# A change to a kernel

A Trainium2 kernel in raw Bass for eight cores. Each change is traced through the code before it is run; then its result is given, and at the end why.

## The inputs

From the reference program:

~~~python
kernel_name = 'mk_seq_postln_d1_jaxref_1024_0dbc5d'
def setup_inputs(seed: int = 0):
    np.random.seed(seed)
    _w = jnp.asarray
    def _L0_attn_setup():
        import jax, jax.numpy as jnp
        import numpy as np
        B, L, D, H = (4, 4096, 1024, 16)
        HD = D // H
        SCALE = 1.0 / np.sqrt(HD)
        key = jax.random.key(seed)
        ks = jax.random.split(key, 6)
        x = jax.random.normal(ks[0], (B, L, D), dtype=jnp.float32)
        Wqkv_w = jax.random.normal(ks[1], (3 * D, D), dtype=jnp.float32) * (1.0 / np.sqrt(D))
        Wqkv_b = jax.random.normal(ks[2], (3 * D,), dtype=jnp.float32) * 0.02
        out_w = jax.random.normal(ks[3], (D, D), dtype=jnp.float32) * (1.0 / np.sqrt(D))
        out_b = jax.random.normal(ks[4], (D,), dtype=jnp.float32) * 0.02
        gamma_raw = jax.random.uniform(ks[5], (H,), dtype=jnp.float32, minval=0.0, maxval=2.0)
        return {'x': x, 'Wqkv_w': Wqkv_w, 'Wqkv_b': Wqkv_b, 'out_w': out_w, 'out_b': out_b, 'gamma_raw': gamma_raw}
    _L0_attn_in = _L0_attn_setup()
    def _L0_ffn_setup():
        import jax, jax.numpy as jnp
        import numpy as np
        D_IN, D_HID = (1024, 4096)
        def _ternary(key, shape):
            return jax.random.randint(key, shape, -1, 2).astype(jnp.float32)
        def _tlin(x, w, s):
            return jnp.einsum('bsi,oi->bso', x, w) * s
        key = jax.random.key(seed)
        ks = jax.random.split(key, 12)
        inv = lambda fan: 1.0 / np.sqrt(fan).astype(np.float32)
        return {'x': jax.random.normal(ks[0], (4, 2048, D_IN), dtype=jnp.float32), 'w1_w': _ternary(ks[1], (D_HID, D_IN)), 'w1_s': jax.random.uniform(ks[2], (D_HID,), dtype=jnp.float32) * inv(D_IN), 'w2_w': _ternary(ks[3], (D_HID, D_IN)), 'w2_s': jax.random.uniform(ks[4], (D_HID,), dtype=jnp.float32) * inv(D_IN), 'h1_w': _ternary(ks[5], (D_HID, D_HID)), 'h1_s': jax.random.uniform(ks[6], (D_HID,), dtype=jnp.float32) * inv(D_HID), 'h2_w': _ternary(ks[7], (D_HID, D_HID)), 'h2_s': jax.random.uniform(ks[8], (D_HID,), dtype=jnp.float32) * inv(D_HID), 'w3_w': _ternary(ks[9], (D_IN, D_HID)), 'w3_s': jax.random.uniform(ks[10], (D_IN,), dtype=jnp.float32) * inv(D_HID)}
    _L0_ffn_in = _L0_ffn_setup()
    _d = {
        "L0_attn_x": _L0_attn_in["x"],
        "L0_attn_Wqkv_w": _L0_attn_in["Wqkv_w"],
        "L0_attn_Wqkv_b": _L0_attn_in["Wqkv_b"],
        "L0_attn_out_w": _L0_attn_in["out_w"],
        "L0_attn_out_b": _L0_attn_in["out_b"],
        "L0_attn_gamma_raw": _L0_attn_in["gamma_raw"],
        "L0_ffn_w1_w": _L0_ffn_in["w1_w"],
        "L0_ffn_w1_s": _L0_ffn_in["w1_s"],
        "L0_ffn_w2_w": _L0_ffn_in["w2_w"],
        "L0_ffn_w2_s": _L0_ffn_in["w2_s"],
        "L0_ffn_h1_w": _L0_ffn_in["h1_w"],
        "L0_ffn_h1_s": _L0_ffn_in["h1_s"],
        "L0_ffn_h2_w": _L0_ffn_in["h2_w"],
        "L0_ffn_h2_s": _L0_ffn_in["h2_s"],
        "L0_ffn_w3_w": _L0_ffn_in["w3_w"],
        "L0_ffn_w3_s": _L0_ffn_in["w3_s"],
    }
    _x0 = _d["L0_attn_x"]
    _d["L0_attn_x"] = jax.random.normal(jax.random.fold_in(jax.random.key(seed), 1), (8, 2048, 1024), dtype=_x0.dtype)
    del _x0
    return _d
~~~

## The kernel

This version passes the check below. Parts that the changes do not touch are left out, as marked.

~~~python
import numpy as np
from contextlib import ExitStack
import concourse.bass as bass
import concourse.mybir as mybir
from concourse.bass_utils import run_bass_kernel_spmd
F32 = mybir.dt.float32
BF16 = mybir.dt.bfloat16
AF = mybir.ActivationFunctionType
ALU = mybir.AluOpType
D = 1024
T = 2048
H = 16
TW = 512
NW = T // TW
NCORE = 8
NCH = T // 128
CF = {}
_o = 0
for _n, _w in (("qkb", 16), ("outb", 8), ("s1", 32), ("s2", 32), ("s1h", 32), ("s2h", 32), ("s3", 8),
               ("gam", 16), ("l0125", 1), ("eps", 1), ("emat", 128), ("tri", 128), ("t1m", 128), ("cvr", 64)):
    CF[_n] = (_o, _w)
    _o += _w
NCF = _o
LEAD = (0, 1, 1, 0)
FILLS = [[(2, 1, 2, 1)] * 4,
# ... lines 26 to 28 left out
PRE = 24
PRE_BANK = (3, 4, 7, 0, 1, 2, 5, 6)
def q_tiles(w):
    return [("qk", w, ot) for ot in range(8)]
def k_tiles(w):
    return [("qk", w, ot) for ot in range(8, 16)]
def v_tiles(w):
    return [("v", w, i) for i in range(8)]
def u_tiles(tb):
    return [("u", tb, ot, th, wi) for i in range(16) for ot in (i, i + 16) for th in range(2) for wi in range(2)]
B22, B11, T1, T4, T3, T7, T6 = range(7)
GROUPS = [("h1", m) for m in range(16)] + [("h2", m) for m in range(16)] + [("w3", m) for m in range(4)]
NG = len(GROUPS)
PLACE = {("h1", 0): (0, 1, 2, 3, 4, 5, 6), ("h2", 0): (7, 8, 2, 3, 4, 0, 1), ("w3", 0): (5, 6, 2, 3, 4, 7, 8),
         ("h1", 1): (2, 3, 4, 5, 6, 7, 8), ("h2", 1): (0, 1, 4, 5, 6, 2, 3), ("w3", 1): (7, 8, 4, 5, 6, 0, 1)}
ROWS_AT = {0: 0, 1: 2}
PLAIN = (16, 32)
NEXT = {"h1": "h2", "h2": "w3"}
def prod(tb, g, k=0):
    return tb * (NG * 7 + 2) + g * 7 + sum(x < g for x in PLAIN) + k
def seven(tb, g):
    return tb * (NG - 2) + g - sum(x < g for x in PLAIN)
PAIR_A = {0: ((2, 7), (3, 8), (1, 9)), 1: ((8, 7), (9, 2), (1, 3))}
ROUND = (0, 4, 5, 6)
def unit_of(tb, g, role):
    if role in ("A11", "A12", "A21"):
        if g == 0 and role == "A21":
            return 10
        return PAIR_A[tb][("A11", "A12", "A21").index(role)][g % 2]
    if g == 0 and role == "A22":
        return 11
    return ROUND[(g + ("A22", "S5", "S2", "S1").index(role)) % 4]
# ... lines 61 to 75 left out
    after = len(tiles)
# ... lines 77 to 84 left out
def panel_of(tile):
    tb, ot = tile[1:3]
    return tb * 32 + 2 * (ot % 16) + ot // 16
def build():
    nc = bass.Bass("TRN2", target_bir_lowering=False)
    def din(name, shape, dtype=F32):
        return nc.dram_tensor(name, list(shape), dtype, kind="ExternalInput").ap()
# ... lines 92 to 101 left out
    yT = nc.dram_tensor("yT", [D, T], F32, kind="ExternalOutput").ap()
    x1d = nc.dram_tensor("x1d", [128, 16384], BF16, kind="Internal").ap()
    spd = nc.dram_tensor("spd", [4, 128, 15, 1024], BF16, kind="Internal").ap()
    TILES, STEP0, AFTER, ENDS = tile_order()
    NT = len(TILES)
    AT = {t: d for d, t in enumerate(TILES)}
    RING = (6, 7, 0, 1, 2, 3, 4, 5)
    def bank_of(d):
        if d < PRE:
            return PRE_BANK[d % 8]
        if d < AFTER:
            return d % 3
        if d < ENDS[0]:
            return RING[(d - ENDS[0]) % 8]
        if d < ENDS[1]:
            return RING[(d - ENDS[0]) % 8]
        return RING[d - ENDS[1]]
    BANK = [bank_of(d) for d in range(NT)]
    USE = []
    seen = [0] * 8
    UEND = []
# ... lines 123 to 127 left out
    PFIRST, PLAST = {}, {}
# ... lines 129 to 132 left out
    PAIRS = [d for d in range(NT) if TILES[d][0] == "u" and TILES[d][4] == 1]
    PAIRNO = {d: j for j, d in enumerate(PAIRS)}
    with ExitStack() as ctx:
        e = ctx.enter_context
        R = e(nc.sbuf_tensor("R", [128, 65536], BF16))
        X1T = e(nc.sbuf_tensor("X1T", [128, 16384], BF16))
        PB = e(nc.sbuf_tensor("PB", [128, 16384], BF16))
        MB = e(nc.sbuf_tensor("MB", [128, 512], F32))
        VR = e(nc.sbuf_tensor("VR", [128, 512], F32))
        RS = e(nc.sbuf_tensor("RS", [128, 512], F32))
        TP = e(nc.sbuf_tensor("TP", [128, 1024], BF16))
        TMPA = e(nc.sbuf_tensor("TMPA", [128, 1024], F32))
        CFS = e(nc.sbuf_tensor("CFS", [128, NCF], F32))
        CBS = e(nc.sbuf_tensor("CBS", [128, 256], BF16))
        GROW = e(nc.sbuf_tensor("GROW", [128, 16], F32))
        LOGG = e(nc.sbuf_tensor("LOGG", [128, 16], F32))
        GCC = e(nc.sbuf_tensor("GCC", [128, 16], F32))
        PS = [e(nc.psum_tensor(f"PS{i}", [128, 512], F32)) for i in range(8)]
        def sem(name):
            return e(nc.semaphore(name))
# ... lines 153 to 164 left out
        p_pr = sem("p_pr")
        v_s, v_c, v_tu, v_t, v_r, v_ac, v_q = (
            sem("v_s"), sem("v_c"), sem("v_tu"), sem("v_t"), sem("v_r"), sem("v_ac"), sem("v_q"))
        s_c, s_g, s_q = sem("s_c"), sem("s_g"), sem("s_q")
        p_dn, p_sc, p_tr, p_y, p_kv = sem("p_dn"), sem("p_sc"), sem("p_tr"), sem("p_y"), sem("p_kv")
        ev = [sem(f"ev{i}") for i in range(8)]
        v_tab, v_qt, v_m, v_kw, v_sg, v_st = (
            sem("v_tab"), sem("v_qt"), sem("v_m"), sem("v_kw"), sem("v_sg"), sem("v_st"))
        v_sq, v_mrs, v_ap, v_nrm = sem("v_sq"), sem("v_mrs"), sem("v_ap"), sem("v_nrm")
        s_gate, s_tab, s_y, s_sb, s_rb, s_ln, s_rs = (
            sem("s_gate"), sem("s_tab"), sem("s_y"), sem("s_sb"), sem("s_rb"), sem("s_ln"), sem("s_rs"))
        def cf(name, i=0, n=None):
            o, w = CF[name]
            return CFS[:, o + i: o + i + (w if n is None else n)]
        IDENT = CBS[:, 0:128]
        ONESM = CBS[:, 128:256]
# ... lines 181 to 183 left out
        KT = PS[7][:].bitcast(BF16)
        SC = (PS[3], PS[4])
        YB, KVB = PS[5], PS[6]
        def qw(w, c, t0=0, n=512):
            o = (w % 2) * 12288 + c * 512 + t0
            return R0a[:, o:o + n]
        def kw(w, c, t0=0, n=512):
            o = (w % 2) * 12288 + 4096 + c * 512 + t0
            return R0a[:, o:o + n]
        def vw(w, tt, i0, n):
            o = (w % 2) * 12288 + 8192 + tt * 1024 + i0
            return R0a[:, o:o + n]
        def qtil(c, i0=0, n=1024):
            o = 24576 + (c % 2) * 1024 + i0
            return R0a[:, o:o + n]
        KTW = R0a[:, 26624:27648]
        def amat(g, i0=0, n=1024):
            o = 27648 + g * 1024 + i0
            return R0a[:, o:o + n]
        def sbt(c):
            o = 29696 + (c % 2) * 512
            return R0a[:, o:o + 512]
        SF = R0f[:, 15360:15872]
        GC = R0f[:, 15872:16384]
        def yw(w, c=0, n=512):
            o = (w % 2) * 4096 + c * 512
            return R1a[:, o:o + n]
        def r1(oc, n=512):
            return R1f[:, 4096 + oc * 512: 4096 + oc * 512 + n]
        def w2(c, o, n):
            return R1a[:, 16384 + c * 1024 + o: 16384 + c * 1024 + o + n]
        def qkwt(ot, c):
            o = (ot // 8) * 8192 + c * 1024 + (ot % 8) * 128
            return PB[:, o:o + 128]
        MSK = R1f[:, 12288:14336]
        DQ = R1f[:, 14336:15360]
        WUP = R1f[:, 15360:16384]
        def xs(slot, c, n=512):
            o = slot * 4096 + c * 512
            return X1T[:, o:o + n]
        Rf = Ra.bitcast(F32)
        ONESF = CFS[:, CF["tri"][0]:CF["tri"][0] + 128]
        def place(p, i0, n):
            if p < 7:
                return Ra[:, 0:57344].rearrange("p (i q) -> p i q", q=3584)[:, i0:i0 + n, p * 512:p * 512 + 512]
            return X1T[:, (p - 7) * 8192:(p - 6) * 8192].rearrange("p (i q) -> p i q", q=512)[:, i0:i0 + n, :]
        def opnd(kind, tb, o, i):
            p = PLACE[kind, tb][o]
            a = i * 3584 + p * 512
            return Ra[:, a:a + 512] if p < 7 else X1T[:, (p - 7) * 8192 + i * 512:(p - 7) * 8192 + i * 512 + 512]
        def unit(u, o=0, n=2048):
            if u < 8:
                return PB[:, u * 2048 + o:u * 2048 + o + n]
            return Ra[:, 57344 + (u - 8) * 2048 + o:57344 + (u - 8) * 2048 + o + n]
        def unit_f(u, j):
            a = 28672 + (u - 8) * 1024 + j * 512
            return Rf[:, a:a + 512]
        XU = (2, 3, 1, 0)
        def x1(tb, th, c):
            if tb == 0:
                return xs(th, c)
            q = th * 8 + c
            return unit(XU[q // 4], (q % 4) * 512, 512)
        def r2(n, oc):
            a = ((n % 2) * 8 + oc) * 1792 + ROWS_AT[(n - 4) // 2] * 256
            return Rf[:, a:a + 512]
        def ln_row(n, oc, m=512):
            return r1(oc, m) if n < 4 else r2(n, oc)
        def ln_b(n, oc, m=512):
            return xs(n, oc, m)
        def ln_q(n, oc, m=512):
            return yw(n, oc, m)
        def mean_of(n):
            return MB[:] if n < 4 else (unit_f(8, 0), unit_f(9, 1))[n % 2]
        def var_of(n):
            return VR[:] if n < 4 else (unit_f(8, 1), unit_f(10, 0))[n % 2]
        def rstd_of(n):
            return RS[:] if n < 4 else (unit_f(9, 0), unit_f(10, 1))[n % 2]
        ACC = (VR[:], RS[:])
        ACCQ = (unit_f(11, 0), unit_f(11, 1))
        SQ = TP[:].bitcast(F32)
        TB12, TB21 = TP[:, 0:512], TP[:, 512:1024]
        EB, CB, MC = TMPA[:, 0:512], TMPA[:, 512:1024], MB[:]
        def staged(g):
            return TP[:] if g == 0 else unit(10 + g % 2, 0, 1024)
        def banks(G):
            return [PS[3 * (G % 2) + i][:] for i in range(3)]
        def gh(tb, g):
            return tb * 32 + g
        def ln_src(n, oc):
            return AT[("op", n, oc)]
        def tmpa(j):
            return TMPA[:, (j % 2) * 512:(j % 2) * 512 + 512]
        def evac(d):
            return ev[BANK[d]], USE[d] + 1
# ... lines 279 to 283 left out
        block = e(nc.Block())
        @block.sync
        def _(q):
            q.dma_start(out=CFS[:], in_=cfp).then_inc(d_cf, 16)
            q.dma_start(out=CBS[:], in_=cbp).then_inc(d_cb, 16)
            q.wait_ge(d_xv[3], 32)
            q.dma_start(out=TMPA[:], in_=vb).then_inc(d_vb, 16)
            q.wait_ge(p_dn, PRE)
            for w in range(NW):
                for oc in range(8):
                    if w > 0:
                        q.wait_ge(v_nrm, 8 * (w - 1) + oc + 1)
                    q.dma_start(out=r1(oc), in_=xTr[:, oc, w * TW:(w + 1) * TW]).then_inc(d_xr, 16)
            for w in range(NW):
                q.wait_ge(v_nrm, 8 * (w + 1))
                q.dma_start(out=x1d[:, w * 4096:(w + 1) * 4096], in_=X1T[:, w * 4096:(w + 1) * 4096]).then_inc(d_xs, 16)
            def store_rows(n):
                for oc in range(8):
                    q.wait_ge(v_nrm, 8 * n + oc + 1)
                    q.dma_start(out=yTr[:, oc, (n - 4) * TW:(n - 3) * TW], in_=ln_row(n, oc)).then_inc(d_out, 16)
            q.wait_ge(d_xs, 64)
            for tb in range(2):
                for li, kind in enumerate(("h1", "h2")):
                    k = 2 * tb + li
                    for m in range(15):
                        q.wait_ge(s_g, 4 * gh(tb, 16 * li + m) + 2)
                        q.dma_start(out=spd[k, :, m, :], in_=staged(16 * li + m)).then_inc(d_sp[m % 2], 16)
                    q.wait_ge(d_sp[0], 16 * 8 * (k + 1))
                    q.wait_ge(d_sp[1], 16 * 7 * (k + 1))
                    for j, o in enumerate((T7, T6)):
                        q.wait_ge(p_pr, prod(tb, 16 * li + 15, j + 1))
                        q.dma_start(out=place(PLACE[NEXT[kind], tb][o], 0, 15),
                                    in_=spd[k, :, :, j * 512:(j + 1) * 512]).then_inc(d_rl[j], 16)
                for m in range(4):
                    if m > 0:
                        q.wait_ge(v_r, 16 * tb + 4 * m)
                    q.dma_start(out=unit(10).rearrange("p (w c t) -> p w c t", w=2, c=2),
                                in_=x1r[:, 2 * tb:2 * tb + 2, m::4, :]).then_inc(d_res, 16)
                if tb == 0:
                    for i, u in enumerate(XU):
                        q.wait_ge(p_pr, prod(0, 35, 1 if i == 3 else 0))
                        q.dma_start(out=unit(u), in_=x1d[:, 8192 + i * 2048:8192 + (i + 1) * 2048]).then_inc(d_xu, 16)
                store_rows(4 + 2 * tb)
                store_rows(5 + 2 * tb)
            q.wait_ge(d_out, 16 * 32)
        @block.gpsimd
        def _(g):
            def load_x(w):
                g.dma_start(out=X1T[:, w * 4096:(w + 1) * 4096].rearrange("p (c t) -> p c t", c=8),
                            in_=xTr[:, :, w * TW:(w + 1) * TW]).then_inc(d_x[w], 16)
            def load_w2(src, done):
                g.dma_start(out=R1a[:, 16384:24576].rearrange("p (c o) -> p c o", c=8), in_=src).then_inc(done, 16)
            def panel(n):
                tb, j = n // 32, n % 32
                if j >= 4:
                    g.wait_ge(p_dn, PLAST[n - 4] + 1)
                elif tb == 0:
                    g.wait_ge(p_dn, AT[("qk", 3, 15)] + 1)
                else:
                    g.wait_ge(p_pr, prod(0, 35, 2 + j))
                g.dma_start(out=unit(4 + n % 4), in_=w12[j // 2 + 16 * (j % 2)]).then_inc(d_wt[n % 4], 16)
            def block_of(kind, m, role):
                src, step = {"h1": (h1p, 16), "h2": (h2p, 16), "w3": (w3p, 4)}[kind]
                return src[m + (step if role[1] == "2" else 0)][:, 0:2048] if role[2] == "1" else \
                    src[m + (step if role[1] == "2" else 0)][:, 2048:4096]
            def load_block(tb, i, role):
                kind, m = GROUPS[i]
                g.dma_start(out=unit(unit_of(tb, i, role)), in_=block_of(kind, m, role)).then_inc(d_a[role][i % 2], 16)
            wv = wTr[:, :, 2048:3072]
            for c in range(8):
                g.dma_start(out=xs(0, c), in_=xTr[:, c, 0:TW]).then_inc(d_xv[c], 16)
                g.dma_start(out=w2(c, 0, 1024), in_=wv[:, c, :]).then_inc(d_xv[c], 16)
            for i, done in ((0, d_q), (1, d_k)):
                for j in range(4):
                    o = i * 8192 + j * 2048
                    g.dma_start(out=PB[:, o:o + 2048].rearrange("p (c o) -> p c o", c=2),
                                in_=wTr[:, 2 * j:2 * j + 2, i * 1024:(i + 1) * 1024]).then_inc(done[j], 16)
            for j in range(2):
                g.dma_start(out=X1T[:, 4096 + j * 2048:4096 + (j + 1) * 2048].rearrange("p (c t) -> p c t", c=4),
                            in_=xTr[:, 4 * j:4 * j + 4, TW:2 * TW]).then_inc(d_x1[j], 16)
            load_x(2)
            g.wait_ge(p_dn, AT[("v", 1, 7)] + 1)
            load_w2(outTr, d_ow)
            load_x(3)
            for w in (2, 3):
                g.wait_ge(p_dn, AT[("op", w - 2, 7)] + 1)
                load_w2(wv, d_vw)
                g.wait_ge(p_dn, AT[("v", w, 7)] + 1)
                load_w2(outTr, d_ow)
            for tb in range(2):
                for j in range(32):
                    if j == 24:
                        if tb == 0:
                            g.wait_ge(v_m, 2 * NCH)
                            g.wait_ge(v_qt, NCH)
                            g.wait_ge(v_kw, NCH)
                        else:
                            g.wait_ge(v_nrm, 48)
                        for role in ("A11", "A12", "A21", "A22"):
                            load_block(tb, 0, role)
                    panel(tb * 32 + j)
                g.wait_ge(p_dn, ENDS[tb])
                for role in ("A11", "A12", "A21"):
                    load_block(tb, 1, role)
                for i in range(1, NG):
                    if i > 1:
                        g.wait_ge(p_pr, prod(tb, i - 1))
                        for role in ("A11", "A12", "A21"):
                            load_block(tb, i, role)
                    g.wait_ge(p_pr, prod(tb, i - 1, 1))
                    load_block(tb, i, "A22")
        @block.tensor
        def _(t):
            def dense(d):
                tl = TILES[d]
                kind = tl[0]
                if kind == "u" and PFIRST[panel_of(tl)] == d:
                    k = panel_of(tl)
                    t.wait_ge(d_wt[k % 4], 16 * (k // 4 + 1))
                if ENDS[0] <= d < ENDS[0] + 8 and BANK[d] < 6:
                    t.wait_ge(v_r, 12 if BANK[d] < 3 else 16)
# ... lines 405 to 416 left out
                    w, tt, ih = tl[1], tl[2] // 2, tl[2] % 2
                    if tl[2] == 0 and w >= 2:
                        t.wait_ge(d_vw, 16 * (w - 1))
                    for c in range(8):
                        if tl[2] == 0 and w == 1 and c % 4 == 0:
                            t.wait_ge(d_x1[c // 4], 16)
                        mm = t.matmul(bank, xs(w, c)[:, tt * 128:tt * 128 + 128], w2(c, ih * 512, 512),
                                      start=(c == 0), stop=(c == 7))
                elif kind == "op":
                    w, oc = tl[1], tl[2]
                    if oc == 0:
                        t.wait_ge(s_y, 8 * (w + 1))
                        if w < 3:
                            t.wait_ge(d_ow, 16 * (w + 1))
                    for c in range(8):
                        mm = t.matmul(bank, w2(c, oc * 128, 128), yw(w, c), start=(c == 0), stop=(c == 7))
                elif kind in ("lm", "lq") and tl[1] >= 4:
                    n = tl[1]
                    t.wait_ge(v_ac if kind == "lm" else v_q, 14 * ((n - 4) // 2) + 13 + n % 2)
                    mm = t.matmul(bank, ONESF, (ACC if kind == "lm" else ACCQ)[n % 2], start=True, stop=True)
                elif kind in ("lm", "lq"):
                    n = tl[1]
                    t.wait_ge(s_rb, 8 * n + 8)
                    for c in range(8):
                        mm = t.matmul(bank, ONESM, ln_b(n, c) if kind == "lm" else ln_q(n, c),
                                      start=(c == 0), stop=(c == 7))
                else:
                    tb, ot, th, wi = tl[1:]
                    if tb == 0 and ot == 0 and th == 0 and wi == 0:
                        t.wait_ge(v_nrm, 16)
                    if tb == 1 and ot == 0 and th == 0 and wi == 0:
                        t.wait_ge(d_xu, 64)
                    k = panel_of(tl)
                    for c in range(8):
                        mm = t.matmul(bank, unit(4 + k % 4, wi * 1024 + c * 128, 128), x1(tb, th, c),
                                      start=(c == 0), stop=(c == 7))
                mm.then_inc(p_dn, 1)
            def scores(c, g):
                w, cl = c // 4, c % 4
                if 2 * c + g > 0:
                    t.wait_ge(v_m, 2 * c + g)
                for i in range(4):
                    for p0 in (0, 64):
                        mm = t.matmul(SC[p0 // 64][:, i * 128:i * 128 + 128],
                                      kw(w, 4 * g + i, cl * 128, 128)[p0:p0 + 64, :],
                                      qw(w, 4 * g + i, cl * 128, 128)[p0:p0 + 64, :],
                                      start=True, stop=True, tile_position=(p0, 0))
                mm.then_inc(p_sc, 1)
            def ktrans(c):
                if c == 0:
                    t.wait_ge(d_cb, 16)
                    for i in range(4, 8):
                        t.wait_ge(*evac(AT[("qk", 0, 8 + i)]))
                else:
                    t.wait_ge(v_kw, c)
                for pr in range(8):
                    mm = t.transpose(KT[:, pr * 128:pr * 128 + 128], kw(c // 4, pr, (c % 4) * 128, 128), IDENT)
                mm.then_inc(p_tr, 1)
            def yout(c, g):
                w, cl = c // 4, c % 4
                t.wait_ge(v_m, 2 * c + g + 1)
                t.wait_ge(v_qt, c + 1)
                if g == 0:
                    t.wait_ge(s_sb, c + 1)
                if 2 * c + g > 0:
                    t.wait_ge(s_y, 2 * c + g)
                for i in range(4):
                    pr = 4 * g + i
                    for p0 in (0, 64):
                        t.matmul(YB[p0:p0 + 64, i * 128:i * 128 + 128], sbt(c)[p0:p0 + 64, pr * 64:pr * 64 + 64],
                                 qtil(c, pr * 128, 128)[p0:p0 + 64, :], start=True, stop=False, tile_position=(p0, p0))
                    for p0 in (0, 64):
                        mm = t.matmul(YB[p0:p0 + 64, i * 128:i * 128 + 128], vw(w, cl, pr * 128 + p0, 64),
                                      amat(g, (p0 // 64 * 4 + i) * 128, 128), start=False, stop=True,
                                      tile_position=(0, p0))
                mm.then_inc(p_y, 1)
            def kvout(c):
                w, cl = c // 4, c % 4
                t.wait_ge(v_kw, c + 1)
                if c > 0:
                    t.wait_ge(v_st, c)
                for pr in range(8):
                    for p0 in (0, 64):
                        mm = t.matmul(KVB[p0:p0 + 64, pr * 64:pr * 64 + 64], KTW[:, pr * 128 + p0:pr * 128 + p0 + 64],
                                      vw(w, cl, pr * 128 + p0, 64), start=True, stop=True, tile_position=(0, p0))
                mm.then_inc(p_kv, 1)
            def first_round(r):
                for c in range(8):
                    if r == 0:
                        t.wait_ge(d_xv[c], 32)
                    elif c % 2 == 0:
                        t.wait_ge((d_q, d_k)[r - 1][c // 2], 16)
                    for i in range(8):
                        d = r * 8 + i
                        bank = PS[BANK[d]][:]
                        if c == 0 and r > 0:
                            t.wait_ge(ev[BANK[d]], USE[d])
                        if r == 0:
                            mm = t.matmul(bank, xs(0, c)[:, (i // 2) * 128:(i // 2) * 128 + 128],
                                          w2(c, (i % 2) * 512, 512), start=(c == 0), stop=(c == 7),
                                          skip_group_check=True)
                        else:
                            mm = t.matmul(bank, qkwt(r * 8 - 8 + i, c), xs(0, c), start=(c == 0), stop=(c == 7),
                                          skip_group_check=True)
                        if c == 7:
                            mm.then_inc(p_dn, 1)
            def banks_free(tb, g):
                if g < 2:
                    for i in range(3):
                        t.wait_ge(ev[3 * g + i], UEND[tb][3 * g + i])
                elif GROUPS[g - 2][0] == "w3":
                    t.wait_ge(v_r, 16 * tb + 4 * (g - 33))
                else:
                    t.wait_ge(s_g, 4 * (gh(tb, g) - 1))
            def products(tb, g):
                kind, m = GROUPS[g]
                n = seven(tb, g)
                Y, W, X = banks(g)
                banks_free(tb, g)
                for k, (bank, role, o) in enumerate(((Y, "S5", B22), (W, "S2", B11), (X, "S1", T1), (Y, "A22", T4),
                                                     (W, "A11", T3), (Y, "A12", T7), (W, "A21", T6))):
                    if k < 3:
                        t.wait_ge(v_s, 5 * n + k + 1)
                    elif k == 3:
                        t.wait_ge(v_c, 5 * n + 1)
                        t.wait_ge(d_a["A22"][g % 2], 16 * (18 * tb + g // 2 + 1))
                    elif k == 4:
                        t.wait_ge(d_a["A11"][g % 2], 16 * (18 * tb + g // 2 + 1))
                    elif k == 5:
                        t.wait_ge(v_c, 5 * n + 2)
                        t.wait_ge(v_s, 5 * n + 4)
                    else:
                        t.wait_ge(v_c, 5 * n + 3)
                        t.wait_ge(v_s, 5 * n + 5)
                    if g in (17, 33) and k >= 2:
                        t.wait_ge(v_t, 10 * tb + (5 if g == 33 else 0) + k - 1)
                    u = unit_of(tb, g, role)
                    for c in range(16):
                        if g == 0 and k == 0 and c in (0, 15):
                            t.wait_ge(v_tu, 16 * tb + 15 + c // 15)
                        mm = t.matmul(bank, unit(u, c * 128, 128), opnd(kind, tb, o, c), start=(c == 0 and k < 3),
                                      stop=(c == 15), skip_group_check=True)
                    mm.then_inc(p_pr, 1)
            def plain(tb, g):
                kind, m = GROUPS[g]
                hh = gh(tb, g)
                Y, W, X = banks(g)
                Z = PS[6][:]
                banks_free(tb, g)
                t.wait_ge(ev[6], UEND[tb][6])
                for role in ("A11", "A21", "A12", "A22"):
                    t.wait_ge(d_a[role][g % 2], 16 * (18 * tb + g // 2 + 1))
                for k, (bank, role, o) in enumerate(((Y, "A11", B11), (Z, "A21", B11), (X, "A12", B22), (W, "A22", B22),
                                                     (Y, "A12", T7), (Z, "A22", T7), (X, "A11", T6), (W, "A21", T6))):
                    u = unit_of(tb, g, role)
                    if k == 0:
                        t.wait_ge(s_g, 4 * (hh - 1))
                    elif k in (4, 6):
                        t.wait_ge(d_rl[k // 2 - 2], 16 * (2 * tb + g // 16))
                    for c in range(16):
                        if k == 0 and c == 15:
                            t.wait_ge(s_g, 4 * hh)
                        mm = t.matmul(bank, unit(u, c * 128, 128), opnd(kind, tb, o, c), start=(c == 0 and k < 4),
                                      stop=(c == 15), skip_group_check=True)
                    mm.then_inc(p_pr, 1)
            def group(tb, g):
                if g in PLAIN:
                    plain(tb, g)
                else:
                    products(tb, g)
            for r in range(3):
                first_round(r)
            for w in range(NW):
                d = STEP0[w]
                for d in range(d, d + LEAD[w]):
                    dense(d)
                d = STEP0[w] + LEAD[w]
                if w == 0:
                    for i in range(4):
                        t.wait_ge(*evac(AT[("qk", 0, 8 + i)]))
                else:
                    for i in (5, 6, 7):
                        t.wait_ge(*evac(AT[("qk", w, 8 + i)]))
                for cl in range(4):
                    c = 4 * w + cl
                    n0, n1, n2, n3 = FILLS[w][cl]
                    scores(c, 0)
                    ktrans(c)
# ... lines 605 to 616 left out
                    d += 1
            t.wait_ge(v_m, 2 * NCH)
            t.wait_ge(s_y, 2 * NCH)
            t.wait_ge(v_st, NCH)
# ... lines 621 to 632 left out
        def _(v):
# ... lines 634 to 689 left out
            def sum_s5(tb, g):
                v.wait_ge(d_a["A11"][g % 2], 16 * (18 * tb + g // 2 + 1))
                v.wait_ge(d_a["A12"][g % 2], 16 * (18 * tb + g // 2 + 1))
                if g > 0:
                    v.wait_ge(p_pr, prod(tb, g - 1, 2))
                v.tensor_tensor(unit(unit_of(tb, g, "S5")), unit(unit_of(tb, g, "A11")), unit(unit_of(tb, g, "A12")),
                                ALU.add).then_inc(v_s, 1)
            def sum_s2(tb, g):
                v.wait_ge(d_a["A21"][g % 2], 16 * (18 * tb + g // 2 + 1))
                v.wait_ge(d_a["A22"][g % 2], 16 * (18 * tb + g // 2 + 1))
                if g > 0:
                    v.wait_ge(p_pr, prod(tb, g - 1, 3))
                v.tensor_tensor(unit(unit_of(tb, g, "S2")), unit(unit_of(tb, g, "A21")), unit(unit_of(tb, g, "A22")),
                                ALU.add).then_inc(v_s, 1)
            def sum_s1(tb, g):
                if g > 0:
                    v.wait_ge(p_pr, prod(tb, g - 1, 6 if g - 1 in PLAIN else 4))
                v.tensor_tensor(unit(unit_of(tb, g, "S1")), unit(unit_of(tb, g, "A11")), unit(unit_of(tb, g, "A22")),
                                ALU.add).then_inc(v_s, 1)
            def differences(tb, g):
                a12, a21 = unit(unit_of(tb, g, "A12")), unit(unit_of(tb, g, "A21"))
                v.tensor_tensor(a12, unit(unit_of(tb, g, "A22")), a12, ALU.subtract).then_inc(v_s, 1)
                v.tensor_tensor(a21, unit(unit_of(tb, g, "A11")), a21, ALU.subtract).then_inc(v_s, 1)
            def sum_t1(tb, g):
                p = PLACE[GROUPS[g][0], tb]
                v.wait_ge(s_g, 4 * gh(tb, g))
                v.tensor_tensor(place(p[T1], 0, 8), place(p[B11], 0, 8), place(p[B22], 0, 8), ALU.add)
                v.tensor_tensor(place(p[T1], 8, 8), place(p[B11], 8, 8), place(p[B22], 8, 8), ALU.add).then_inc(v_t, 1)
            def diff_t4(tb, g):
                p = PLACE[GROUPS[g][0], tb]
                v.wait_ge(d_rl[0], 16 * (2 * tb + g // 16))
                v.tensor_tensor(place(p[T4], 0, 8), place(p[B11], 0, 8), place(p[T7], 0, 8), ALU.subtract)
                v.tensor_tensor(place(p[T4], 8, 8), place(p[B11], 8, 8), place(p[T7], 8, 8), ALU.subtract
                                ).then_inc(v_t, 1)
            def diff_t3(tb, g):
                p = PLACE[GROUPS[g][0], tb]
                v.wait_ge(d_rl[1], 16 * (2 * tb + g // 16))
                v.tensor_tensor(place(p[T3], 0, 8), place(p[B22], 0, 8), place(p[T6], 0, 8), ALU.subtract)
                v.tensor_tensor(place(p[T3], 8, 8), place(p[B22], 8, 8), place(p[T6], 8, 8), ALU.subtract
                                ).then_inc(v_t, 1)
            def sum_t7(tb, g):
                p = PLACE[GROUPS[g][0], tb]
                v.wait_ge(p_pr, prod(tb, g, 6))
                v.wait_ge(v_t, 10 * tb + 5 * (g // 16 - 1) + 2)
                v.tensor_tensor(place(p[T7], 0, 8), place(p[T7], 0, 8), place(p[B22], 0, 8), ALU.add)
                v.tensor_tensor(place(p[T7], 8, 8), place(p[T7], 8, 8), place(p[B22], 8, 8), ALU.add).then_inc(v_t, 1)
            def sum_t6(tb, g):
                p = PLACE[GROUPS[g][0], tb]
                v.wait_ge(p_pr, prod(tb, g, 8))
                v.wait_ge(v_t, 10 * tb + 5 * (g // 16 - 1) + 3)
                v.tensor_tensor(place(p[T6], 0, 8), place(p[B11], 0, 8), place(p[T6], 0, 8), ALU.add)
                v.tensor_tensor(place(p[T6], 8, 8), place(p[B11], 8, 8), place(p[T6], 8, 8), ALU.add).then_inc(v_t, 1)
            def row_of(tb, m, k):
                return ((4 + 2 * tb, m + 4), (5 + 2 * tb, m), (4 + 2 * tb, m), (5 + 2 * tb, m + 4))[k]
            def residual(tb, m, k, src):
                n, oc = row_of(tb, m, k)
                o = ((n % 2) * 2 + (oc >= 4)) * 512
                if k == 0:
                    v.wait_ge(d_res, 16 * (4 * tb + m + 1))
                v.scalar_tensor_tensor(r2(n, oc), src, cf("s3", oc, 1), unit(10, o, 512), ALU.mult, ALU.add
                                       ).then_inc(v_r, 1)
                if m > 0 or k >= 2:
                    v.wait_ge(v_r, 16 * tb + 4 * m + k + 1)
                    if m == 0:
                        n0, oc0 = row_of(tb, 0, k - 2)
                        v.tensor_tensor(ACC[n % 2], r2(n0, oc0), r2(n, oc), ALU.add).then_inc(v_ac, 1)
                    else:
                        v.wait_ge(v_ac, 14 * tb + 2 + 4 * (m - 1) + k - (2 if k >= 2 else 0) + 0)
                        v.tensor_tensor(ACC[n % 2], ACC[n % 2], r2(n, oc), ALU.add).then_inc(v_ac, 1)
            def squares(tb, m, k):
                n, oc = row_of(tb, m, k)
                if m == 0 and k < 2:
                    return
                done = 14 * tb + (4 * m + k - 2)
                v.wait_ge(s_q, 16 * tb + 4 * m + k + 1)
                if done - 14 * tb >= 2:
                    v.wait_ge(v_q, done - 1)
                v.tensor_tensor(ACCQ[n % 2], ACCQ[n % 2], SQ, ALU.add).then_inc(v_q, 1)
            def plain_out(tb, g):
                kind, m = GROUPS[g]
                Y, W, X = banks(g)
                sum_t1(tb, g)
                sum_s5(tb, g + 1)
                sum_s2(tb, g + 1)
                diff_t4(tb, g)
                diff_t3(tb, g)
                if kind == "w3":
                    v.wait_ge(p_pr, prod(tb, g, 6))
                    v.wait_ge(d_sp[0], 16 * 8 * (2 * tb + 2))
                    v.wait_ge(d_sp[1], 16 * 7 * (2 * tb + 2))
                    residual(tb, m, 0, PS[6][:])
                sum_s1(tb, g + 1)
                sum_t7(tb, g)
                if kind == "w3":
                    v.wait_ge(p_pr, prod(tb, g, 7))
                    residual(tb, m, 1, X)
                    residual(tb, m, 2, Y)
                    v.wait_ge(p_pr, prod(tb, g, 8))
                    residual(tb, m, 3, W)
                    squares(tb, m, 2)
            def combos(tb, g):
                kind, m = GROUPS[g]
                n = seven(tb, g)
                Y, W, X = banks(g)
                nxt = g + 1 < NG
                if g > 0:
                    differences(tb, g)
                if g - 1 in PLAIN:
                    sum_t6(tb, g - 1)
                if kind == "w3":
                    squares(tb, m - 1, 3)
                v.wait_ge(p_pr, prod(tb, g, 2))
                v.wait_ge(s_c, 2 * n + 1)
                v.tensor_tensor(EB, W, EB, ALU.add).then_inc(v_c, 1)
                v.wait_ge(p_pr, prod(tb, g, 4))
                v.wait_ge(v_c, 5 * n + 1)
                if kind != "w3" and gh(tb, g) > 0:
                    v.wait_ge(s_g, 4 * (gh(tb, g) - 1) + 1)
                v.tensor_tensor(CB, EB, Y, ALU.subtract).then_inc(v_c, 1)
                if kind == "w3":
                    v.wait_ge(v_c, 5 * n + 2)
                    residual(tb, m, 0, CB)
                if nxt and g + 1 not in PLAIN:
                    sum_s5(tb, g + 1)
                v.wait_ge(p_pr, prod(tb, g, 5))
                v.tensor_tensor(EB, EB, W, ALU.subtract).then_inc(v_c, 1)
                if kind == "w3":
                    v.wait_ge(v_c, 5 * n + 3)
                    residual(tb, m, 1, EB)
                    squares(tb, m, 0)
                if nxt and g + 1 not in PLAIN:
                    sum_s2(tb, g + 1)
                    sum_s1(tb, g + 1)
                v.wait_ge(p_pr, prod(tb, g, 6))
                v.wait_ge(s_c, 2 * n + 2)
                v.tensor_tensor(Y, MC, Y, ALU.subtract).then_inc(v_c, 1)
                if kind == "w3":
                    v.wait_ge(v_c, 5 * n + 4)
                    residual(tb, m, 2, Y)
                    squares(tb, m, 1)
                v.wait_ge(p_pr, prod(tb, g, 7))
                v.tensor_tensor(W, MC, W, ALU.subtract).then_inc(v_c, 1)
                if kind == "w3":
                    v.wait_ge(v_c, 5 * n + 5)
                    residual(tb, m, 3, W)
                    squares(tb, m, 2)
                    if m == 3:
                        squares(tb, m, 3)
            def group_out(tb, g):
                if g in PLAIN:
                    plain_out(tb, g)
                else:
                    combos(tb, g)
            def mean_rstd(n):
                v.wait_ge(s_rs, n + 1)
                v.tensor_mul(mean_of(n), mean_of(n), rstd_of(n)).then_inc(v_mrs, 1)
            def apply(n, a, b):
                for oc in range(a, b):
                    v.tensor_mul(ln_row(n, oc), ln_row(n, oc), rstd_of(n)).then_inc(v_ap, 1)
                v.wait_ge(v_mrs, n + 1)
                for oc in range(a, b):
                    v.wait_ge(v_ap, 8 * n + oc + 1)
                    v.tensor_sub(xs(n, oc) if n < 4 else ln_row(n, oc), ln_row(n, oc), mean_of(n)).then_inc(v_nrm, 1)
            def qscale(c):
                w, cl = c // 4, c % 4
                if cl == 0 and w == 0:
                    v.wait_ge(s_tab, 2)
                if cl == 0:
                    for ot in (1, 3, 5, 7) if w == 0 else (5, 6, 7):
                        v.wait_ge(*evac(AT[("qk", w, ot)]))
                if c >= 2:
                    v.wait_ge(p_y, 2 * c - 2)
                src = R0a[:, (w % 2) * 12288:(w % 2) * 12288 + 4096].rearrange("p (c t) -> p c t", c=8)
                v.tensor_tensor(qtil(c).rearrange("p (c t) -> p c t", c=8), src[:, :, cl * 128:cl * 128 + 128],
                                DQ.rearrange("p (c t) -> p c t", c=8), ALU.mult).then_inc(v_qt, 1)
            def mask(c, g):
                v.wait_ge(p_sc, 2 * c + g + 1)
                v.tensor_tensor(amat(g, 0, 512), SC[0][:], MSK[:, g * 1024:g * 1024 + 512], ALU.mult)
                v.tensor_tensor(amat(g, 512, 512), SC[1][:], MSK[:, g * 1024 + 512:g * 1024 + 1024], ALU.mult
                                ).then_inc(v_m, 1)
            def kscale(c):
                v.wait_ge(p_tr, c + 1)
                if c > 0:
                    v.wait_ge(p_kv, c)
                v.tensor_tensor(KTW[:, 0:512], KT[:, 0:512], WUP[:, 0:512], ALU.mult)
                v.tensor_tensor(KTW[:, 512:1024], KT[:, 512:1024], WUP[:, 512:1024], ALU.mult).then_inc(v_kw, 1)
            def state_decay(c):
                if c > 0:
                    v.wait_ge(v_st, c)
                v.wait_ge(s_sb, c + 1)
                v.tensor_mul(SF, SF, GC).then_inc(v_sg, 1)
            def state_add(c):
                v.wait_ge(p_kv, c + 1)
                v.wait_ge(v_sg, c + 1)
                v.tensor_tensor(SF, SF, KVB[:], ALU.add).then_inc(v_st, 1)
# ... lines 885 to 890 left out
            for h in range(H):
                p0 = (h % 2) * 64
                v.tensor_copy(GC[p0:p0 + 64, (h // 2) * 64:(h // 2) * 64 + 64],
                              GCC[p0:p0 + 64, h:h + 1].broadcast_to((64, 64)))
            v.wait_ge(s_tab, 2)
            o = CF["tri"][0]
# ... lines 897 to 937 left out
            def first_sums(tb, tl):
                if tl == ("u", tb, 30, 1, 1):
                    sum_s5(tb, 0)
                elif tl == ("u", tb, 15, 1, 1):
                    sum_s2(tb, 0)
                elif tl == ("u", tb, 31, 1, 1):
                    sum_s1(tb, 0)
                    differences(tb, 0)
# ... lines 946 to 979 left out
        def _(s):
# ... lines 981 to 1004 left out
            def stat_src(n, k):
                s.wait_ge(*evac(ln_src(n, 2 * k)))
                s.wait_ge(*evac(ln_src(n, 2 * k + 1)))
                s.copy(ln_b(n, 2 * k, 1024), ln_row(n, 2 * k, 1024)).then_inc(s_rb, 1)
                s.wait_ge(p_dn, AT[("op", n, 7)] + 1)
                s.activation(ln_q(n, 2 * k, 1024), ln_row(n, 2 * k, 1024), AF.Square).then_inc(s_rb, 1)
            def rstd(n):
                s.wait_ge(*evac(AT[("lq", n)]))
                s.activation(var_of(n), var_of(n), AF.Ln, bias=cf("eps")).then_inc(s_ln, 1)
                s.wait_ge(s_ln, n + 1)
                s.activation(rstd_of(n), var_of(n), AF.Exp, scale=-0.5).then_inc(s_rs, 1)
            def square_row(tb, m, k):
                n, oc = ((4 + 2 * tb, m + 4), (5 + 2 * tb, m), (4 + 2 * tb, m), (5 + 2 * tb, m + 4))[k]
                s.wait_ge(v_r, 16 * tb + 4 * m + k + 1)
                if m == 0 and k < 2:
                    dst = ACCQ[n % 2]
                else:
                    dst = SQ
                    done = 14 * tb + 4 * m + k - 2
                    if done > 0:
                        s.wait_ge(v_q, done)
                s.activation(dst, r2(n, oc), AF.Square).then_inc(s_q, 1)
# ... lines 1027 to 1048 left out
            def group_copies(tb, g):
                kind, m = GROUPS[g]
                n = seven(tb, g)
                hh = gh(tb, g)
                Y, W, X = banks(g)
# ... lines 1054 to 1059 left out
                else:
                    s.wait_ge(s_g, 4 * (hh - 1) + 2)
                s.copy(EB, Y).then_inc(s_c, 1)
                if kind == "w3":
                    square_row(tb, m - 1, 3)
                s.wait_ge(p_pr, prod(tb, g, 3))
                if n > 0:
                    s.wait_ge(v_c, 5 * n)
                if g == 0:
                    s.wait_ge(v_nrm, (32, 48)[tb])
                s.copy(MC, X).then_inc(s_c, 1)
            def group_out(tb, g):
                kind, m = GROUPS[g]
                Y, W, X = banks(g)
                if g not in PLAIN:
                    group_copies(tb, g)
                if kind == "w3":
                    for k in range(3 if m < 3 else 4):
                        square_row(tb, m, k)
                elif g in PLAIN:
                    gelus(tb, g, ((p_pr, prod(tb, g, 6), PS[6][:]), (p_pr, prod(tb, g, 7), X), (p_pr, prod(tb, g, 7), Y),
                                  (p_pr, prod(tb, g, 8), W)))
                else:
                    n = 5 * seven(tb, g)
                    gelus(tb, g, ((v_c, n + 2, CB), (v_c, n + 3, EB), (v_c, n + 4, Y), (v_c, n + 5, W)))
            def y_store(c, g):
                w, cl = c // 4, c % 4
                s.wait_ge(p_y, 2 * c + g + 1)
                dst = yw(w, 4 * g, 2048).rearrange("p (c t) -> p c t", c=4)[:, :, cl * 128:cl * 128 + 128]
                s.copy(dst, YB[:].rearrange("p (c t) -> p c t", c=4)).then_inc(s_y, 1)
            def state_cast(c):
                s.wait_ge(v_st, c + 1)
                s.copy(sbt(c + 1), SF).then_inc(s_sb, 1)
# ... lines 1093 to 1098 left out
            for h in range(H):
                p0, pr = (h % 2) * 64, h // 2
                o = ((pr // 4) * 2 + h % 2) * 512 + (pr % 4) * 128
                s.activation(MSK[:, o:o + 128], cf("emat"), AF.Exp, scale=LOGG[:, h:h + 1])
                s.activation(DQ[p0:p0 + 64, pr * 128:pr * 128 + 128], cf("t1m")[p0:p0 + 64, :], AF.Exp,
                             scale=LOGG[p0:p0 + 64, h:h + 1])
                op = s.activation(WUP[:, h * 64:h * 64 + 64], cf("cvr"), AF.Exp, scale=LOGG[:, h:h + 1],
                                  bias=cf("l0125"))
# ... lines 1107 to 1166 left out
def _panels(w):
    O, I = w.shape
    no, ni = O // 128, I // 128
    return np.ascontiguousarray(w.reshape(no, 128, ni, 128).transpose(0, 3, 2, 1)).reshape(no, 128, I)
def _colvec(v):
    return np.ascontiguousarray(v.reshape(-1, 128).T)
# ... lines 1173 to 1213 left out
~~~

## The check

Each version is built for the chip and then run in the instruction-level simulator with its race detector on. The run must end, and the outputs must be finite and agree with the reference within bounds. A version can fail by a data race, a semaphore race, a deadlock, NaN or inf, wrong values, a read of memory that it has not written, or a refusal by the build. The simulator fills memory that was never written with NaN and refuses most reads of bytes that still belong to an earlier tile. The race detector takes semaphore waits and drains, with what follows from them, as order. Queue order serves between TensorE's matmuls and transposes, except in the row-tile case below; on another engine it does not order a compute instruction's write after an earlier compute instruction's read, whatever the distance. It also counts as data races, when nothing orders them, two engines on one PSUM bank and 32-partition quadrant, reads included; two matmuls from different row tiles of one tiling mode into one bank and quadrant; and two Pool instructions in which different Q7 cores both read or both write the same 16 partitions, the cores being counted from each operand's start partition. A wait on an engine's compute instruction covers its earlier compute instructions. Most reads of SBUF or PSUM bytes last written under another tensor's name are refused, padding included.

## Change 1, to the kernel above

~~~diff
--- before.py
+++ after.py
@@ -474,7 +474,6 @@
                 mm.then_inc(p_tr, 1)
             def yout(c, g):
                 w, cl = c // 4, c % 4
-                t.wait_ge(v_m, 2 * c + g + 1)
                 t.wait_ge(v_qt, c + 1)
                 if g == 0:
                     t.wait_ge(s_sb, c + 1)
@@ -484,11 +483,15 @@
                     pr = 4 * g + i
                     for p0 in (0, 64):
                         t.matmul(YB[p0:p0 + 64, i * 128:i * 128 + 128], sbt(c)[p0:p0 + 64, pr * 64:pr * 64 + 64],
-                                 qtil(c, pr * 128, 128)[p0:p0 + 64, :], start=True, stop=False, tile_position=(p0, p0))
+                                 qtil(c, pr * 128, 128)[p0:p0 + 64, :], start=(i == 0), stop=False,
+                                 tile_position=(p0, p0), skip_group_check=True)
+                t.wait_ge(v_m, 2 * c + g + 1)
+                for i in range(4):
+                    pr = 4 * g + i
                     for p0 in (0, 64):
                         mm = t.matmul(YB[p0:p0 + 64, i * 128:i * 128 + 128], vw(w, cl, pr * 128 + p0, 64),
-                                      amat(g, (p0 // 64 * 4 + i) * 128, 128), start=False, stop=True,
-                                      tile_position=(0, p0))
+                                      amat(g, (p0 // 64 * 4 + i) * 128, 128), start=False, stop=(i == 3),
+                                      tile_position=(0, p0), skip_group_check=True)
                 mm.then_inc(p_y, 1)
             def kvout(c):
                 w, cl = c // 4, c % 4
@@ -538,9 +541,10 @@
                     if k < 3:
                         t.wait_ge(v_s, 5 * n + k + 1)
                     elif k == 3:
-                        t.wait_ge(v_c, 5 * n + 1)
+                        t.wait_ge(s_c, 2 * n + 1)
                         t.wait_ge(d_a["A22"][g % 2], 16 * (18 * tb + g // 2 + 1))
                     elif k == 4:
+                        t.wait_ge(v_c, 5 * n + 1)
                         t.wait_ge(d_a["A11"][g % 2], 16 * (18 * tb + g // 2 + 1))
                     elif k == 5:
                         t.wait_ge(v_c, 5 * n + 2)
@@ -769,9 +773,9 @@
                 kind, m = GROUPS[g]
                 Y, W, X = banks(g)
                 sum_t1(tb, g)
+                diff_t4(tb, g)
                 sum_s5(tb, g + 1)
                 sum_s2(tb, g + 1)
-                diff_t4(tb, g)
                 diff_t3(tb, g)
                 if kind == "w3":
                     v.wait_ge(p_pr, prod(tb, g, 6))
@@ -794,13 +798,13 @@
                 nxt = g + 1 < NG
                 if g > 0:
                     differences(tb, g)
-                if g - 1 in PLAIN:
-                    sum_t6(tb, g - 1)
                 if kind == "w3":
                     squares(tb, m - 1, 3)
                 v.wait_ge(p_pr, prod(tb, g, 2))
                 v.wait_ge(s_c, 2 * n + 1)
                 v.tensor_tensor(EB, W, EB, ALU.add).then_inc(v_c, 1)
+                if g - 1 in PLAIN:
+                    sum_t6(tb, g - 1)
                 v.wait_ge(p_pr, prod(tb, g, 4))
                 v.wait_ge(v_c, 5 * n + 1)
                 if kind != "w3" and gh(tb, g) > 0:
~~~

### Trace

1. The diff, hunk by hunk.
   - `yout` (a): the wait `v_m >= 2c+g+1` leaves the head of the function.
   - `yout` (b): eight state matmuls into YB (PS[5]) run first with `start=(i == 0)`. Then comes the `v_m` wait, then eight `amat` matmuls with `stop=(i == 3)`; the group check is skipped.
   - `products`: k=3 waits `s_c >= 2n+1` instead of `v_c >= 5n+1`, which moves to k=4.
   - `plain_out`: `diff_t4` moves ahead of `sum_s5`/`sum_s2`.
   - `combos`: `sum_t6(g-1)` moves behind the EB add.

2. `yout` flags. Does one start per partition half keep every column's sum? At i=0, p0=0 writes partitions 0-63 (quadrants 0, 1) and p0=64 writes quadrants 2, 3. The Trainium skill's PSUM page says a starting matmul clears the bits of the whole bank over the quadrants it writes. Columns 128-511 therefore have clear bits, and i=1..3 with `start=False` overwrite and set them. All starts precede the first `amat` matmul, so those eight add onto set bits. No later start destroys a partial sum. The last one carries `p_y`, as before. Every column gets exactly one state and one intra term.

3. `yout` operands before `v_m`. Does the early half read or write anything that only `v_m` guarded? It reads `qtil(c)`, closed by `v_qt >= c+1`, and `sbt(c)`, closed by `s_sb >= c+1` at g=0 with g=1 behind it.
   - It writes YB. For 2c+g > 0, `s_y >= 2c+g` covers the Scalar read. For c=0, g=0 the last user of bank 5 is pre-tile 22, ("qk",0,14), and `ktrans(0)` waits for its evacuation.
   - `amat` and `vw` are still read only after `v_m`.
   - Row tiles: (0,0) and (64,64) write different quadrants. The K=128 matmuls are of another tiling mode, and the overlap of modes is no wider than before.
   - `mask` for c+1 waits `p_sc`, whose position against `yout` lies in lines left out but is unaltered.

4. k=3 in `products`, bank side. `A22*T4` accumulates into Y. Who reads Y? `s.copy(EB, Y).then_inc(s_c, 1)` is increment 2n+1 and the MC copy is 2n+2: for n=0, 1 and 2. So `s_c >= 2n+1` closes Y. W is read by Vector's EB add, `v_c` 5n+1, and k=4, the next writer of W, waits that. While k=3 writes Y, Vector is on W and Scalar on X: three banks.

5. k=3, operand side. T4 for g=17 and 33 has its own `v_t` wait: k=3 gives 10tb+2 and 10tb+7. For h1 the `v_tu` waits at k=0 precede; the producer, `dense_out`, is left out, so its inner order is not judged. A22 has its `d_a` wait.

6. What else leaned on `p_pr` product 4 implying `v_c` 5n+1? `sum_s1(g+1)` writes ROUND[(g+4)%4], the A22 unit of g, which `differences(g)` read on the same Vector queue. Its printed wait is `prod(tb, g, 4)`, and that no longer implies the differences finished. Is it a write after an unordered read? In `combos` the call stands after `v.wait_ge(p_pr, prod(tb, g, 5))`. PE's k=4 now waits `v_c` 5n+1, an increment issued after `differences(g)`. That closes it. `sum_s5(g+1)`, after product 4, writes the S2 unit of g, whose reader is PE's k=1. The CB subtract waits `v_c` 5n+1 itself.

7. `diff_t4` earlier. It used to stand behind `prod(tb,g,2)`. Is place T4 free without that? At g=16 `sum_t1` waits `s_g >= 4*gh`, and `combos(15)` has already waited product 7 of group 15, past its T4 read at k=3. At g=32 group 31 does the same. B11 is covered by that `s_g`, T7 by `d_rl[0]` and `s_g`. It is still the second `v_t` increment. The sync queue's reload needs group 15/31 products and staged stores only, nothing from `sum_s5(g+1)`, so no cycle forms.

8. `sum_t6` later. The EB add waits `p_pr` product 2 of g and `s_c`, and neither needs T6. PE first needs T6 at k=6, `v_t` 5 or 10. The update sits before Vector's wait on product 4, so it is reached. Its read-before-write against `diff_t3` is closed by its `v_t` ...+3 wait. `squares` touches only ACCQ and SQ, with waits of its own.

9. Weighing. No fault was met. The riskiest new access is the `sum_s1` overwrite of A22, closed by the product-5 wait together with k=4's `v_c`. Next is the shared start in YB, closed by the whole-bank clearing. The residual doubt is the unseen h1 T4 producer. The forecast is that the version passes.

Verdict before the run: it passes the check (chance of passing: 88 in 100).

### Result

The version failed with a data race.

~~~text
RaceCondition: Single-core race (core 0)
WRITE(PB) without proper synchronization with prior op READ(PB) which is DVE instruction #844, but this WRITE is only synchronized with DVE instructions through #839. The current op is SDMA packets on SWDGE queue 0 (qPoolDynamic) engines 0,1,2,3,4,5,6,7,8,9,10,11,12,13,14,15 (#211 on engine 0).
Prior Instruction I-16982 : DVE TensorTensor out=[dt.bfloat16@R_set+57344:[[65536, 128], [1, 2048]]] in=[dt.bfloat16@PB_set+12288:[[16384, 128], [1, 2048]], dt.bfloat16@R_set+57344:[[65536, 128], [1, 2048]]] op=AluOpType.subtract  update:S[v_s]++1
Current Instruction I-673 :  PL DMACopy out=[dt.bfloat16@PB_set+12288:[[16384, 128], [1, 2048]]] in=[dt.float32@w12_set+262144:[[2048, 128], [1, 2048]]] queue=qPoolDynamic mode=Copy oob_is_err=True cce_op=AluOpType.bypass single_packet=False ant_dge_precooked=False  update:S[d_wt2]+=16
~~~

## Trying a fix

The write is the load of w12[1] into unit 6 (PB+12288, `d_wt2`): `panel(34)`, tb=1 and j=2. The read, DVE #844, subtracts unit 8 (R+57344) from unit 6 in place: the first subtract of `differences(0, 35)`, where A12 is unit 8 and A22 is ROUND[3], unit 6. The load waits only for `prod(0, 35, 4)`. That closes PE's A22 read. It used to close the Vector read too, since k=3 waited `v_c` 5n+1, here 166, issued after the subtracts. The change moved that wait to k=4, so product 4 reaches DVE only through #839. Trace step 6 checked `sum_s1` but missed this load. The load needs order after `differences(0, 35)`; product 5 supplies it and keeps k=3 early. Panel 35 already waits product 5, and panels 32 and 33 overwrite S2 and S1, last read by PE at k=1 and k=2.

~~~diff
--- before.py
+++ after.py
@@ -341,5 +341,5 @@
                     g.wait_ge(p_dn, AT[("qk", 3, 15)] + 1)
                 else:
-                    g.wait_ge(p_pr, prod(0, 35, 2 + j))
+                    g.wait_ge(p_pr, prod(0, 35, 2 + j if j < 2 else 5))
                 g.dma_start(out=unit(4 + n % 4), in_=w12[j // 2 + 16 * (j % 2)]).then_inc(d_wt[n % 4], 16)
             def block_of(kind, m, role):
~~~

Product 5 follows PE's wait for `v_c` 166, which covers both subtracts of `differences(0, 35)`, and it also follows the A22 matmuls of k=3. Panels 34 and 35 now share one threshold. Nothing in group 35 needs a panel of tb=1, and its blocks were issued earlier on Pool, so no cycle forms. Semaphore totals stay unchanged. The remaining risk is another reader that leaned on product 4, perhaps in a left-out line; the printed users show none. Chance of passing: 90 in 100.

The patched version passed the check.

The pass confirms that the overwrite of unit 6 is now ordered after `differences(0, 35)`; the patched version was not run on a chip. The patch cures the fault with somewhat more order than the read needs: the load of `panel(34)` can no longer overlap the k=4 matmuls of group 35, where, by the printed code though not run, a wait on `v_s` 169 beside product 4 would also do. Change 1 stays whole. No other printed place needs mending, and no hunk was tested alone.

## Why change 1 failed

The deciding rule, from the check's text and the message: the overwrite needs a semaphore path from the read. Before the change that path ran from Vector's EB add through PE's k=3 to product 4, so one wait in `panel` covered two readers of A22, PE and Vector. A chip has no other order either. The Trainium skill says engines run in parallel and synchronize only through semaphores. A late Vector would read w12 data and spoil A12. How often that happens is not run.

The trace in hindsight. Step 6 went wrong. It asked "What else leaned on `p_pr` product 4 implying `v_c` 5n+1?" and then tested only Vector's own accesses: `sum_s1`, `sum_s5` and the CB subtract. It did not look at the product waits on the DMA queues, so the Pool queue's `g.wait_ge(p_pr, prod(0, 35, 2 + j))` in `panel` was not visited. The printed lines give the race.

The neighbour j=3 holds: it overwrites A11 (unit 7), which `differences` also reads, but after product 5, which now carries the `v_c` wait. Step 6's own findings on `sum_s1` and `sum_s5` stand.

Step 9's "No fault was met" falls with the omission, and so does its claim that the `sum_s1` overwrite is the riskiest new access: the unguarded one was the overwrite of unit 6 by `panel(34)`. Step 7 names only one of two `p_pr` waits that `diff_t4` stood behind: `sum_s2(tb, g + 1)` came before it as well and waits `prod(tb, g, 3)`. Its conclusion holds, because it shows T4 free without any product of group g.

To carry over. When a matmul's wait is weakened or moved to a later matmul, list every wait on that matmul's completion count, on all queues including DMA, and check which other engine's reads or writes of the buffer touched after that wait it used to cover.
